# A change to a kernel

A Trainium2 kernel in raw Bass. Each change is traced through the code before it is run; then its result is given, and at the end why.

## The inputs

The reference program's inputs, by name, type and shape:

~~~text
x: float32 [6250, 128]
src: int32 [100000]
dst: int32 [100000]
edge_attr_16: float32 [100000, 16]
edge_attr_64: float32 [100000, 64]
edge_type_16: int32 [100000]
edge_weight: float32 [100000]
node_vec: float32 [6250]
L0_gnn_W_rel: float32 [3, 16, 128, 128]
L0_gnn_b_rel: float32 [3, 128]
L0_gnn_W_loop: float32 [3, 128, 128]
L0_gnn_W_gat: float32 [3, 128, 128]
L0_gnn_attn_l: float32 [3, 4, 32]
L0_gnn_attn_r: float32 [3, 4, 32]
L0_gnn_b_gat: float32 [3, 128]
L0_gnn_W_fuse: float32 [256, 128]
L0_gnn_b_fuse: float32 [128]
L0_gnn_W_gate: float32 [129, 128]
L0_gnn_b_gate: float32 [128]
L1_gnn_W1: float32 [128, 128]
L1_gnn_b1: float32 [128]
L1_gnn_g1: float32 [128]
L1_gnn_bt1: float32 [128]
L1_gnn_We1: float32 [256, 128]
L1_gnn_be1: float32 [128]
L1_gnn_We2: float32 [128, 1]
L1_gnn_be2: float32 [1]
L1_gnn_Wn1: float32 [128, 128]
L1_gnn_bn1: float32 [128]
L1_gnn_Wn2: float32 [128, 1]
L1_gnn_bn2: float32 [1]
L1_gnn_Wg: float32 [256, 128]
L1_gnn_bg: float32 [128]
L1_gnn_g2: float32 [128]
L1_gnn_bt2: float32 [128]
L2_gnn_W_lin: float32 [128, 128]
L2_gnn_W_edge: float32 [128, 16]
L2_gnn_att_src: float32 [1, 4, 32]
L2_gnn_att_dst: float32 [1, 4, 32]
L2_gnn_att_edge: float32 [1, 4, 32]
L2_gnn_bias: float32 [128]
L2_gnn_ln_gamma: float32 [128]
L2_gnn_ln_beta: float32 [128]
L3_gnn_Wt: float32 [1, 64]
L3_gnn_bt: float32 [64]
L3_gnn_Wq1: float32 [128, 128]
L3_gnn_bq1: float32 [128]
L3_gnn_Wk1: float32 [128, 128]
L3_gnn_bk1: float32 [128]
L3_gnn_Wv1: float32 [128, 128]
L3_gnn_bv1: float32 [128]
L3_gnn_We1: float32 [128, 128]
L3_gnn_Wskip1: float32 [128, 128]
L3_gnn_bskip1: float32 [128]
L3_gnn_Wq2: float32 [128, 128]
L3_gnn_bq2: float32 [128]
L3_gnn_Wk2: float32 [128, 128]
L3_gnn_bk2: float32 [128]
L3_gnn_Wv2: float32 [128, 128]
L3_gnn_bv2: float32 [128]
L3_gnn_We2: float32 [128, 128]
L3_gnn_Wskip2: float32 [128, 128]
L3_gnn_bskip2: float32 [128]
~~~

## The kernel

This version passes the check below. Parts that the changes do not touch are left out, as marked.

~~~python
from contextlib import ExitStack
import concourse.bass as bass
from concourse import mybir
F32 = mybir.dt.float32
BF16 = mybir.dt.bfloat16
I32 = mybir.dt.int32
U32 = mybir.dt.uint32
ALU = mybir.AluOpType
ACT = mybir.ActivationFunctionType
AX = mybir.AxisListType.X
P = 128
NODES, EDGES, D = 6250, 100000, 128
RELS, HEADS, DH = 16, 4, 32
# ... lines 14 to 23 left out
GPS = 4
ST = GPS * GT
NGROUPS = (EDGES + NBINS * (GE - 1)) // GE
NSUPER = -(-NGROUPS // GPS)
NGROUPS = NSUPER * GPS
# ... lines 29 to 31 left out
RING = 4
# ... lines 33 to 40 left out
    def __init__(self, engine, sem, start=0):
        self.engine, self.sem, self.start, self.n = engine, sem, start, 0
# ... lines 43 to 64 left out
    engine.nop(nofuse=True)
# ... lines 66 to 97 left out
        before = list(self.g.seen)
# ... lines 99 to 152 left out
def attention_sources(g, name, inp, w_z, flip_w, w_src, w_dst, layer=None):
    a, nc = g.a, g.nc
    rel = layer is not None
# ... lines 156 to 734 left out
def superblock_pairs(engine, step):
    step((0, 0), None)
    for s in range(RING):
        step(after((0, s)), (0, s))
    full = (NSUPER - 1) // RING
    with engine.Fori(1, full) as q:
        for s in range(RING):
            step(after((q, s)), (q, s))
    for s in range(NSUPER - 1 - RING * full):
        step(after((full, s)), (full, s))
    step(None, (full, NSUPER - 1 - RING * full))
def number(qs):
    return qs[0] * RING + qs[1]
def after(qs):
    return (qs[0] + (qs[1] + 1) // RING, (qs[1] + 1) % RING)
def tiles_of(u):
    return bass.ds(u * ST, ST)
def load_bin(engine, g, u, k):
    return engine.value_load(g.bin_row[0:1, bass.ds(u * GPS + k, 1)], min_val=0, max_val=NBINS - 1)
def load_bins(engine, g, u):
    return [load_bin(engine, g, u, k) for k in range(GPS)]
def make_onehot(v, g, u, onehot, onehot_made, place1=None):
    place1 = g.place1[:, :] if place1 is None else place1
    v.tensor_tensor(onehot[:, :, :], place1.unsqueeze(1).to_broadcast([P, ST, P]),
                    g.places[:, tiles_of(u)].unsqueeze(2).to_broadcast([P, ST, P]), ALU.is_equal
                    ).then_inc(onehot_made, 1)
def gather_rows(pool, g, table, index, ring, rows, ring_kept, sums_made, gathered):
# ... lines 762 to 764 left out
    def one(q, s, more=True):
        u = q * TURN + s
        hold(pool, sums_made, GPS * (u - R + 1))
# ... lines 768 to 785 left out
def attention_edges(g, name, table, index, scored_edges=False, conv=None):
# ... lines 787 to 789 left out
    A0 = 0 if conv is None and not scored_edges else Z
    ACC0 = D - Z + A0
    with Pass(g, name) as p:
# ... lines 793 to 796 left out
        onehot = [p.buffer(f"onehot{s}", (P, ST, P)) for s in range(RING)]
        if conv is None:
# ... lines 799 to 813 left out
        (ring_kept, onehot_made, onehot_flipped, flipped_kept, dst_spread, score_made, score_turned, rising_made, top_made,
         fall_made, top_turned, arg_made, weight_made, weight_kept, rate_made, sums_scaled, rows_weighted, sums_made, sums_taken,
         chain, cleared) = (p.semaphore(n) for n in (
             "ring_kept", "onehot_made", "onehot_flipped", "flipped_kept", "dst_spread", "score_made", "score_turned",
# ... lines 818 to 820 left out
        if conv is not None:
# ... lines 822 to 829 left out
        place_b, weight_b = g.bank[2][:, P:2 * P], g.bank[2][:, 2 * P:2 * P + ST * HEADS]
# ... lines 831 to 836 left out
        with nc.Block() as block:
# ... lines 838 to 841 left out
            def _(sp):
                if conv is not None:
                    sp.dma_start(w_e[:, :], a[f"L3_gnn_We{conv}"]).then_inc(w_in, 16)
                def load(q, s):
                    u = q * 2 + s
                    if conv is not None:
# ... lines 848 to 861 left out
            def _(pe):
                if conv is not None:
                    pe.wait_ge(w_in, 16)
                def flip_onehot(n):
                    u, s = number(n), n[1]
                    hold(pe, flipped_kept, u)
                    if conv is None:
# ... lines 869 to 871 left out
                    else:
                        pe.wait_ge(onehot_made, u + 1)
                        hold(pe, half_taken, 2 * u)
                        for j in range(ST):
                            ins = pe.transpose(flip_b[:, j * P:(j + 1) * P], onehot[s][:, j, :], g.ident[:, :])
                    ins.then_inc(onehot_flipped, 1)
                def spread_dst(n, bins):
                    u, s = number(n), n[1] % 2
                    pe.wait_ge(flipped_kept, u + 1)
                    hold(pe, score_made, u)
                    for j in range(ST):
                        ins = pe.matmul(dst_b[:, j * 3 * HEADS:(j + 1) * 3 * HEADS], flippedT[s][:, j, :],
                                        dst_parts(g)[:, bass.ds(bins[j // GT], 1), 0:3 * HEADS]
                                        .rearrange("p b c -> p (b c)"), start=True, stop=True)
                    ins.then_inc(dst_spread, 1)
                def spread_half(n, half, bins):
                    u, s = number(n), n[1] % 2
# ... lines 889 to 892 left out
                    for j in range(ST // 2):
                        tile = half * (ST // 2) + j
                        pe.matmul(flip_b[:, j * P:(j + 1) * P], flippedT[s][:, tile, :],
                                  g.dst[:, bass.ds(bins[tile // GT], 1), :].rearrange("p b c -> p (b c)"),
# ... lines 897 to 900 left out
                def turn_scores(n):
                    u, s = number(n), n[1] % 2
# ... lines 903 to 907 left out
                def turn_top(m):
                    u, s = number(m), m[1] % 2
                    pe.wait_ge(fall_made, u + 1)
                    hold(pe, arg_made, u)
                    hold(pe, rate_made, u)
                    park(pe)
                    for j in range(ST):
                        pe.transpose(top_b[:, j * HEADS:(j + 1) * HEADS], top[s][:, j * P:(j + 1) * P],
                                     g.ident[0:HEADS, 0:HEADS])
                    pe.matmul(fall_b, fall[:, 0:1].to_broadcast([HEADS, P]), g.ident[0:HEADS, 0:HEADS],
                              start=True, stop=True).then_inc(top_turned, 1)
                def sum_group(o, k):
                    u, s = number(o), o[1]
                    if k == 0:
                        pe.wait_ge(rows_weighted, u + 1)
                        pe.wait_ge(weight_kept, u + 1)
                        hold(pe, sums_taken, GPS * u)
                    if k == 3:
                        pe.wait_ge(sums_taken, GPS * u + 1)
                    for j in range(k * GT, (k + 1) * GT):
                        ins = pe.matmul(sum_b[k % 3], onehot[s][:, j, :], rows[s][:, j, A0:W],
                                        start=j == k * GT, stop=j == (k + 1) * GT - 1)
                    ins.then_inc(sums_made, 1)
                def step(n, m, o):
                    bins = []
                    if o:
                        for k in range(GPS - 1):
                            sum_group(o, k)
                    if n:
                        flip_onehot(n)
                        bins += [load_bin(pe, g, number(n), k) for k in range(GPS)]
                    if o:
                        sum_group(o, 3)
                    if n and conv is None:
                        spread_dst(n, bins)
                    if n and conv is not None:
                        spread_half(n, 0, bins)
                    if m:
                        turn_top(m)
                    if n and conv is not None:
                        spread_half(n, 1, bins)
                    if n:
                        turn_scores(n)
                superblocks(pe, step)
            @block.scalar
            def _(act):
                def narrow_ahead(n):
                    act.wait_ge(onehot_made, number(n) + 1)
                    hold(act, onehot_flipped, number(n))
                    act.activation(narrow[:, :, :].rearrange("p t c -> p (t c)"),
                                   onehot[n[1]][:, :, :].rearrange("p t c -> p (t c)"), ACT.Copy
                                   ).then_inc(narrow_made, 1)
                def step(n, m, o):
                    if n:
                        u, s = number(n), n[1] % 2
                        act.wait_ge(onehot_flipped, u + 1)
                        if conv is None:
                            hold(act, dst_spread, u - 1)
                        else:
                            hold(act, half_ready, 2 * (u - 1))
                        act.activation(flippedT[s][:, :, :].rearrange("p t c -> p (t c)"),
                                       narrow_b[:, :] if conv is None else flip_b[:, :], ACT.Copy).then_inc(flipped_kept, 1)
                    if m:
                        u, s = number(m), m[1]
                        act.wait_ge(top_turned, u + 1)
                        hold(act, sums_scaled, u - 1)
                        act.activation(rate[s % 2][:, :], fall_b, ACT.Exp).then_inc(rate_made, 1)
                        act.wait_ge(arg_made, u + 1)
                        hold(act, rows_weighted, u)
                        act.activation(weight_b, arg[:, :, :].rearrange("p t h -> p (t h)"), ACT.Exp).then_inc(weight_made, 1)
                        act.activation(zrows(s)[:, :, :, DH], arg[:, :, :], ACT.Exp).then_inc(weight_kept, 1)
                    if n and conv is None:
                        narrow_ahead(after(n))
                if conv is None:
                    narrow_ahead((0, 0))
                superblocks(act, step)
            @block.vector
            def _(v):
                v.memset(top[1][:, :], 0.0).then_inc(cleared, 1)
                v.tensor_copy(place_b, g.place1[:, :]).then_inc(cleared, 1)
                v.wait_ge(cleared, 2)
                LA = 3 if scored_edges else 2
                LB = 0
# ... lines 991 to 997 stand in the diff
                        v.wait_ge(gathered[s], seen[s] + 16 * ST * (n[0] + 1))
                    tiles = slice(half * (ST // 2), (half + 1) * (ST // 2))
                    v.wait_ge(half_ready, 2 * u + half + 1)
                    e = flip_b[:, 512:1024].rearrange("p (t c) -> p t c", c=D)
                    qd = flip_b[:, 0:512].rearrange("p (t c) -> p t c", c=D)
                    kr = rows[s][:, tiles, 0:D]
                    zr = zrows(s)[:, tiles, :, 0:DH]
                    v.tensor_tensor(zr, zr, e.rearrange("p t (h c) -> p t h c", h=HEADS), ALU.add)
                    c.link(v.tensor_tensor(kr, kr, e, ALU.add))
                    v.tensor_tensor(kr, kr, qd, ALU.mult).then_inc(half_taken, 1)
                def scan_up(m):
                    u, s = number(m), m[1] % 2
                    v.wait_ge(score_turned, u + 1)
                    v.wait_ge(fresh_in[s], loads(m))
                    v.tensor_tensor_scan(score_b[0:HEADS, :], fresh[s][:, 0:SLOTS_SB], score_b[0:HEADS, :],
                                         top[1 - s][:, SLOTS_SB - 1:SLOTS_SB], ALU.add, ALU.max).then_inc(rising_made, 1)
                def scan_down(m):
                    u, s = number(m), m[1] % 2
                    hold(v, top_turned, u - 1)
                    v.wait_ge(rising_made, u + 1)
                    v.tensor_tensor_scan(top[s][:, ::-1], fresh[s][:, SLOTS_SB:0:-1], score_b[0:HEADS, ::-1], -BIG,
                                         ALU.add, ALU.max).then_inc(top_made, 1)
                def find_fall(m):
                    u, s = number(m), m[1] % 2
                    v.wait_ge(top_made, u + 1)
                    hold(v, top_turned, u)
                    v.tensor_scalar(fall[:, :], top[1 - s][:, SLOTS_SB - 1:SLOTS_SB], top[s][:, 0:1], 0.0,
                                    ALU.subtract, ALU.min).then_inc(fall_made, 1)
                def subtract_top(m):
                    u, s = number(m), m[1]
                    v.wait_ge(rate_made, u + 1)
                    hold(v, weight_kept, u)
                    v.tensor_tensor(arg[:, :, :].rearrange("p t h -> p (t h)"),
                                    score[s % 2][:, :, :].rearrange("p t h -> p (t h)"), top_b, ALU.subtract
                                    ).then_inc(arg_made, 1)
                def make_score(n, c):
                    u, s = number(n), n[1]
                    sc = score[s % 2][:, :, :]
                    if conv is not None:
                        v.wait_ge(half_taken, 2 * u + 2)
                        v.tensor_reduce(sc, rows[s][:, :, 0:D].rearrange("p t (h c) -> p t h c", h=HEADS), AX, ALU.add
                                        ).then_inc(score_made, 1)
                        return
                    v.wait_ge(gathered[s], seen[s] + 16 * ST * (n[0] + 1))
                    v.wait_ge(dst_spread, u + 1)
                    c.link(v.tensor_reduce(spread[:, :, :].rearrange("p t h -> p (t h)"),
                                           dst_b.rearrange("p (b k) -> p b k", k=3), AX, ALU.add))
                    c.link(v.tensor_tensor(sc, zrows(s)[:, :, :, DH], spread[:, :, :], ALU.add))
                    if scored_edges:
                        c.link(v.tensor_tensor(sc, sc, g.edge_score[:, tiles_of(u), :], ALU.add))
                    v.scalar_tensor_tensor(sc, sc, 0.2, sc, ALU.mult, ALU.max).then_inc(score_made, 1)
                def weigh_rows(m):
                    u, s = number(m), m[1]
                    v.wait_ge(weight_made, u + 1)
                    zr = zrows(s)[:, :, :, 0:DH]
                    v.tensor_tensor(zr, zr, weight_t.unsqueeze(3).to_broadcast([P, ST, HEADS, DH]), ALU.mult
                                    ).then_inc(rows_weighted, 1)
                def scale_sums(o, c, bins):
                    u, s = number(o), o[1] % 2
                    az = g.acc[:, bass.ds(bins[0], 1), D:D + ZW].rearrange("p b (h z) -> p (b h) z", h=HEADS)
                    v.wait_ge(rate_made, u + 1)
                    c.link(v.scalar_tensor_tensor(factor[:, :], rate[s][:, :], g.hot[:, bass.ds(u, 1)],
                                                  g.cold[:, bass.ds(u, 1)].to_broadcast([P, HEADS]), ALU.mult, ALU.add))
                    hold(v, sums_taken, GPS * u)
                    v.tensor_tensor(az, az, factor[:, :].unsqueeze(2).to_broadcast([P, HEADS, HZ]), ALU.mult
                                    ).then_inc(sums_scaled, 1)
                def add_sums(o, k, bins):
                    u = number(o)
                    v.wait_ge(sums_made, GPS * u + k + 1)
                    if k == 0:
                        v.wait_ge(sums_scaled, u + 1)
                    hold(v, sums_taken, GPS * u + k)
                    part = g.acc[:, bass.ds(bins[k], 1), ACC0:D + ZW].rearrange("p b c -> p (b c)")
                    v.tensor_tensor(part, part, sum_b[k % 3], ALU.add).then_inc(sums_taken, 1)
                def step(n, m, o):
                    if o is None:
                        start = LA if m else 0
                    else:
                        start = 2 * LA + LB + number(o) * (LA + LB + LC)
                        if m is None:
                            start -= LA
                    c = Chain(v, chain, start)
# ... lines 1080 to 1091 stand in the diff
                    if o:
# ... lines 1093 to 1109 stand in the diff
                        if o:
                            add_sums(o, 3, bins)
                        if m:
                            weigh_rows(m)
                        if n:
                            onehot_ahead(after(n))
                    assert c.n == (LA if n else 0) + (LB if m else 0) + (LC if o else 0)
                onehot_ahead((0, 0))
                superblocks(v, step)
def plain_sums(g):
    return g.acc[:, :, :].rearrange("p b c -> p (b c)")[:, 0:NBINS * D].rearrange("p (b c) -> p b c", c=D)
def gated_edges(g):
    a, nc = g.a, g.nc
    W = 2 * D + 1
    with Pass(g, "edges1") as p:
        ring = p.buffer("ring", (P, 2 * RING * ST), U32)
        sums = plain_sums(g)
        spare = g.acc[:, :, :].rearrange("p b c -> p (b c)")[:, NBINS * D:]
        rows = [spare[:, s * ST * W:(s + 1) * ST * W].rearrange("p (t c) -> p t c", c=W) for s in range(RING - 1)]
        rows.append(p.buffer("rows3", (P, ST, W))[:, :, :])
        onehot = [p.buffer(f"onehot{s}", (P, ST, P)) for s in range(RING)]
        flippedT = p.buffer("onehotT", (P, ST, P))
        we2, be2 = p.buffer("we2", (P, D)), p.buffer("be2", (P, 1))
        dot, gate = p.buffer("dot", (P, ST)), p.buffer("gate", (P, ST))
        wt, bt = p.buffer("wt", (P, 64)), p.buffer("bt", (P, 64))
        feat = [p.buffer(f"feat{s}", (P, ST, P)) for s in range(2)]
        rel, half_pi = p.buffer("rel", (P, ST)), p.buffer("half_pi", (P, 1))
        room = g.edge_score[:, :, :].rearrange("p t h -> p (t h)")
        featT = room[:, 0:2 * ST * P].rearrange("p (s c) -> p s c", s=2)
        turns, angle = (room[:, at:at + ST * 64].rearrange("p (t k) -> p t k", t=ST)
                        for at in (2 * ST * P, 2 * ST * P + ST * 64))
        gathered, seen = g.gathered, p.gathers_before()
        message_in = [p.semaphore(f"message_in{s}") for s in range(2)]
        feat_out = [p.semaphore(f"feat_out{s}") for s in range(2)]
        (ring_kept, onehot_made, onehot_flipped, flipped_kept, dst_spread, dot_made, gate_made, rows_weighted,
         sums_made, sums_taken, chain, loaded, angle_made, cos_made, feat_flipped, featT_kept) = (
             p.semaphore(n) for n in (
                 "ring_kept", "onehot_made", "onehot_flipped", "flipped_kept", "dst_spread", "dot_made", "gate_made",
                 "rows_weighted", "sums_made", "sums_taken", "chain", "weights_in", "angle_made", "cos_made",
                 "feat_flipped", "featT_kept"))
        flip_b, dst_b, feat_b, sum_b = g.bank[0], g.bank[1], g.bank[2], [g.bank[3][:, 0:D], g.bank[3][:, 512:512 + D]]
        rec = g.rec.rearrange("(t p) r -> p t r", p=P)
        with nc.Block() as block:
            @block.gpsimd
            def _(pool):
                gather_rows(pool, g, g.table1, g.src_idx, ring, rows, ring_kept,
                            sums_made, gathered)
            @block.sync
            def _(sp):
                load_row(sp, we2, a["L1_gnn_We2"].rearrange("k o -> (o k)"), loaded)
                load_row(sp, be2, a["L1_gnn_be2"], loaded)
                load_row(sp, wt, a["L3_gnn_Wt"].rearrange("o k -> (o k)"), loaded)
                load_row(sp, bt, a["L3_gnn_bt"], loaded)
                def load(q, s):
                    u = q * 2 + s
                    hold(sp, feat_flipped, u - 1)
                    park(sp)
                    sp.dma_start(feat[s][:, :, 64:128], rec[:, bass.ds(u * ST, ST), 0:64]).then_inc(message_in[s], 16)
                def store(q, s):
                    u = q * 2 + s
                    sp.wait_ge(featT_kept, u + 1)
                    park(sp)
                    sp.dma_start(g.edge_feat[:, bass.ds(u * (ST * P), ST * P)], featT[:, s, :]
                                 ).then_inc(feat_out[s], 16)
                load(0, 0)
                load(0, 1)
                store(0, 0)
                with sp.Fori(0, NSUPER // 2 - 1) as q:
                    load(q + 1, 0)
                    store(q, 1)
                    load(q + 1, 1)
                    store(q + 1, 0)
                store(NSUPER // 2 - 1, 1)
                for s in range(2):
                    sp.wait_ge(feat_out[s], 16 * NSUPER // 2)
            @block.tensor
            def _(pe):
                def step(n, o):
                    if n:
                        u, s = number(n), n[1] % 2
                        bins = [load_bin(pe, g, u, 0)]
                        pe.wait_ge(onehot_made, u + 1)
                        hold(pe, flipped_kept, u)
                        for j in range(ST):
                            ins = pe.transpose(flip_b[:, j * P:(j + 1) * P], onehot[n[1]][:, j, :], g.ident[:, :])
                        ins.then_inc(onehot_flipped, 1)
                        bins.append(load_bin(pe, g, u, 1))
                    if o:
                        sum_group(o, 0)
                    if n:
                        bins.append(load_bin(pe, g, u, 2))
                    if o:
                        sum_group(o, 1)
                    if n:
                        bins.append(load_bin(pe, g, u, 3))
                    if n:
                        pe.wait_ge(flipped_kept, u + 1)
                        hold(pe, dot_made, u)
                        for j in range(ST):
                            ins = pe.matmul(dst_b[:, j * P:(j + 1) * P], flippedT[:, j, :],
                                            g.dst[:, bass.ds(bins[j // GT], 1), :].rearrange("p b c -> p (b c)"),
# ... lines 1211 to 1223 left out
                def sum_group(o, k):
                    u, s = number(o), o[1]
                    if k == 0:
                        pe.wait_ge(rows_weighted, u + 1)
                    hold(pe, sums_taken, GPS * u + k - 1)
                    for j in range(k * GT, (k + 1) * GT):
                        ins = pe.matmul(sum_b[k % 2], onehot[s][:, j, :], rows[s][:, j, 0:D],
# ... lines 1231 to 1234 left out
            def _(act):
                act.wait_ge(loaded, 64)
                act.wait_ge(chain, 1)
                def step(n, o):
                    if not n:
                        return
                    u, s = number(n), n[1] % 2
# ... lines 1242 to 1257 left out
            def _(v):
# ... lines 1259 to 1263 left out
                def ahead(n):
                    hold(v, sums_made, GPS * (number(n) - RING + 1))
                    make_onehot(v, g, number(n), onehot[n[1]], onehot_made)
                def take(o, k, bins):
                    u = number(o)
                    v.wait_ge(sums_made, GPS * u + k + 1)
                    acc = sums[:, bass.ds(bins[k], 1), :].rearrange("p b c -> p (b c)")
                    v.tensor_tensor(acc, acc, sum_b[k % 2], ALU.add).then_inc(sums_taken, 1)
                    v.wait_ge(sums_taken, GPS * u + k + 1)
                def step(n, o):
                    if o:
                        u, s = number(o), o[1]
# ... lines 1276 to 1279 left out
                        bins = load_bins(v, g, u)
                    if n:
                        u, s = number(n), n[1]
# ... lines 1283 to 1291 left out
                    if o:
                        take(o, 0, bins)
# ... lines 1294 to 1299 left out
                    if o:
                        take(o, 1, bins)
# ... lines 1302 to 1309 left out
                    if o:
                        take(o, 2, bins)
# ... lines 1312 to 1316 left out
                    if o:
                        take(o, 3, bins)
                    if n:
                        ahead(after(n))
# ... lines 1321 to 1325 left out
def program(nc, a, out):
    ctx = ExitStack()
    with ctx:
# ... lines 1329 to 1336 left out
        bank = [ctx.enter_context(nc.psum_tensor(f"bank{i}", [P, 1024], F32)) for i in range(4)]
# ... lines 1338 to 1352 left out
        before = sb("before", [P, P])
# ... lines 1354 to 1403 left out
        with ExitStack() as ph:
# ... lines 1405 to 1419 left out
            gnum = tb("gnum", [110, GPS])
            gcmp = tb("gcmp", [110, GPS, NBINS])
            gbin, gbin_i = tb("gbin", [110, GPS]), tb("gbin_i", [110, GPS], I32)
            gnum_i = tb("gnum_i", [110, GPS], I32)
# ... lines 1424 to 1450 left out
            with nc.Block() as block:
# ... lines 1452 to 1479 left out
                def _(pool):
                    pool.iota(gnum_i[:, :], [[1, GPS]], base=0, channel_multiplier=GPS).then_inc(gnum_made, 1)
# ... lines 1482 to 1489 left out
                def _(v):
# ... lines 1491 to 1526 left out
                    c.link(v.tensor_tensor(gcmp[:, :, :], last[0:110, :].unsqueeze(1).to_broadcast([110, GPS, NBINS]),
                                           gnum[:, :].unsqueeze(2).to_broadcast([110, GPS, NBINS]), ALU.is_le))
# ... lines 1529 to 1767 left out
        with ExitStack() as ph:
# ... lines 1769 to 1772 left out
            bins, bins_before = tb("bins", [NSUPER, GPS], I32), tb("bins_before", [NSUPER, GPS], I32)
            new, new_bin = tb("new", [NSUPER, SLOTS_SB]), tb("new_bin", [NSUPER, GPS])
# ... lines 1775 to 1781 left out
            with nc.Block() as block:
                @block.sync
                def _(sp):
# ... lines 1785 to 1787 left out
                    sp.dma_start(bins[:, :], bins_d[1:NGROUPS + 1].bitcast(I32).rearrange("(p g) -> p g", p=NSUPER)
# ... lines 1789 to 1819 left out
                def _(v):
# ... lines 1821 to 1825 left out
                    c.link(v.tensor_tensor(new_bin[:, :], bins[:, :], bins_before[:, :], ALU.not_equal))
                    at = new[:, :].rearrange("p (k q) -> p k q", k=GPS)[:, :, 0]
# ... lines 1828 to 1835 left out
        g.nc, g.a, g.out, g.sem, g.bank, g.rec, g.edge_feat = nc, a, out, sem, bank, rec, edge_feat
# ... lines 1837 to 1858 left out
        attention_edges(g, "edges31", table3, src_idx, conv=1)
        conv_close(g, last=False)
        conv_sources(g, 2, h)
        attention_edges(g, "edges32", table3, src_idx, conv=2)
# ... lines 1863 to 1885 left out
~~~

## The check

Each version is built for the chip and then run in the instruction-level simulator with its race detector on. The run must end, and the outputs must be finite and agree with the reference within bounds. A version can fail by a data race, a semaphore race, a deadlock, NaN or inf, wrong values, a read of memory that it has not written, or a refusal by the build. The simulator fills memory that was never written with NaN and refuses most reads of bytes that still belong to an earlier tile.

## Change 1, to the kernel above

~~~diff
--- before.py
+++ after.py
@@ -991,7 +991,7 @@
                 LC = 1
                 def onehot_ahead(n):
                     hold(v, sums_made, GPS * (number(n) - RING + 1))
-                    make_onehot(v, g, number(n), onehot[n[1]], onehot_made, place_b)
+                    make_onehot(v, g, number(n), onehot[n[1]], onehot_made, place_b if conv is None else None)
                 def convolve_half(n, half, c):
                     u, s = number(n), n[1]
                     if half == 0:
@@ -1080,12 +1080,13 @@
                     if m:
                         scan_up(m)
                     if o:
-                        bins = load_bins(v, g, number(o))
+                        bins = [load_bin(v, g, number(o), k) for k in range(2)]
                         scale_sums(o, c, bins)
                         add_sums(o, 0, bins)
                     if m:
                         scan_down(m)
                     if o:
+                        bins += [load_bin(v, g, number(o), k) for k in range(2, GPS)]
                         add_sums(o, 1, bins)
                     if m:
                         find_fall(m)
@@ -1093,17 +1094,17 @@
                         add_sums(o, 2, bins)
                     if n and conv is not None:
                         convolve_half(n, 0, c)
+                        onehot_ahead(after(n))
                     if m and conv is not None:
                         subtract_top(m)
                     if o and conv is not None:
                         add_sums(o, 3, bins)
-                    if m and conv is not None:
-                        weigh_rows(m)
                     if n and conv is not None:
-                        onehot_ahead(after(n))
                         convolve_half(n, 1, c)
                     if n:
                         make_score(n, c)
+                    if m and conv is not None:
+                        weigh_rows(m)
                     if conv is None:
                         if m:
                             subtract_top(m)
~~~

### Trace

1. The hunks, in order, all in the Vector stream of `attention_edges`:
- Hunk 1: for conv passes `make_onehot` gets `None`, so it reads `g.place1` in place of the PSUM view `place_b`.
- Hunk 2: `load_bins` is split; bins 0 and 1 load before `scale_sums`, bins 2 and 3 before `add_sums(o, 1, bins)`. Touches `g.bin_row`.
- Hunk 3a: for conv, `onehot_ahead(after(n))` moves up to follow `convolve_half(n, 0, c)`, ahead of `subtract_top(m)` and `add_sums(o, 3, bins)`. Touches `onehot`, `onehot_made`, `sums_made`.
- Hunk 3b: for conv, `weigh_rows(m)` moves to after `make_score(n, c)`. Touches `zrows`, bank 2, `weight_made`, `rows_weighted`.

2. Hunk 1. Who writes `g.place1`? The writing lines are left out. Its existing reader in this block is `v.tensor_copy(place_b, g.place1[:, :])`, before any step, so the bytes are written before the first new read. Both inputs of the `is_equal` are now SBUF tensors broadcast over `P` partitions from partition 0, so they start in one quadrant. The Trainium skill, page "VectorE: DVE Perf Modes", asks for exactly that of two SBUF inputs. Sharing the port with GpSimd costs time only.

3. Hunk 2. `scale_sums` uses `bins[0]`; `add_sums(o, 0)` uses `bins[0]`; `bins +=` runs before `add_sums(o, 1)`, so indices 2 and 3 exist when used. The index `u * 4 + k` is unchanged, and four values are still loaded per step.

4. Step roles. `superblocks` is left out. From the chain starts (`LA if m else 0`, then `2 * LA + LB + number(o) * ...`), n = t, m = t-1, o = t-2.

5. Hunk 3a, overwrite of the slot. At step t the call makes onehot u = t+1 into slot (t+1) % 4, after `hold(v, sums_made, 4 * (t - 2))`.
- t = 0: slot 1, threshold -8, first use of the slot.
- t = 3: slot 0, threshold 4. PE has finished the four groups of superblock 0, the last readers of `onehot[0]`.
- t = 50: slot 3, threshold 192, covering superblock 47, whose slot is 3.
- Last n: the extra onehot `after(n)` has the same index and wait as before.

Could PE's transposes of superblock t-3 still be reading the slot? `v.wait_ge(half_ready, 2 * u + half + 1)` at step t-3 already lies behind them.

6. Can that hold block in its new place? `add_sums(o, 3)` of step t-1 has o = t-3 and waited for `sums_made >= 4(t-3)+4 = 4(t-2)`. The hold is already met. The earlier `onehot_made` increment keeps its count and order. PE's flip of t+1 still needs `hold(pe, half_taken, 2 * u)`, which is 2t+2, raised by `convolve_half(t, 1)`. So `flip_b` is not overwritten early.

7. Hunk 3b, deadlock question. `weigh_rows(t-1)` now follows `convolve_half(t, 1)` and `make_score(t)`. Do these depend on `rows_weighted >= t`?
- PE waits for it in `sum_group(o, 0)` at PE step t+1 (o = t-1, `u + 1` = t).
- `half_ready` 2t+2 comes from `spread_half(t, 1)` in PE step t, which is earlier.
- PE step t begins with `rows_weighted >= t-1`, given at the end of Vector step t-1.
- `turn_top(t-1)` needs `fall_made >= t`, raised by `find_fall` early in Vector step t.
- ACT step t: `hold(act, rows_weighted, u)` with u = t-1, met by Vector step t-1. ACT step t+1 needs t, raised at the end of Vector step t.

For t = 1: `weigh_rows(0)` waits `weight_made >= 1`, which ACT gives after `arg_made >= 1` from `subtract_top(0)`, earlier in the step. The tail step with n = None that has an m still runs `subtract_top` then `weigh_rows`. No cycle forms.

8. Bank 2 question. `weight_b` and `place_b` lie in columns 128 to 256+4·ST of `g.bank[2]`. `weight_t` is defined in lines left out; its wait on `weight_made` points to `weight_b`. The ACT write for u sits between `arg_made >= u+1` and `weight_made`. The only instruction moved ahead of `subtract_top` is `make_onehot`, which for conv no longer touches PSUM. The read in `weigh_rows(t-1)` stays behind `weight_made >= t`, and ACT's next write is held by `rows_weighted >= t`. `find_fall(t)`, which releases `turn_top(t)`, still follows `weigh_rows(t-1)` in Vector order, as before. What else lives in bank 2 is left out. `turn_scores(t)` can now run beside `weigh_rows(t-1)`, since `score_made` rises first; it collides only if `score_b` shares that 2 KiB bank, and its definition is not printed.

9. Same-engine neighbours. `weigh_rows(m)` writes slot (t-1) % 4; `convolve_half` and `make_score` use slot t % 4, so they are disjoint. Its read of `zr`, written by `convolve_half(t-1, ·)`, is behind `half_taken >= 2t`, waited in `make_score(t-1)`. The PE reader waits on both `rows_weighted` and `weight_kept`. `make_onehot` writes only `onehot`. The chain count is unchanged: two links in the halves and one in `scale_sums`, matching LA = 2 and LC = 1.

10. Weighing. The printed lines show no fault. The riskiest new access is the later PSUM read in `weigh_rows`, closed against ACT by `hold(act, rows_weighted, u)`. The remaining doubt is PE's `turn_scores` overlapping it, on a layout left out. The forecast is a pass.

Verdict before the run: it passes the check (chance of passing: 77 in 100).

### Result

The version passed the check. It also gave the right result on a Trainium2 chip.

## Why change 1 passed

A near version failed with a data race:

~~~text
PsumBankConflict: PSUM bank conflict (core 0): DVE READ(bank2) and the earlier Activation READ(bank2) both use PSUM bank 4, partitions 0-31, and nothing orders them: the earlier instruction is Activation instruction #3372 and engine DVE is only synchronized with Activation instructions through #3371.
Prior Instruction I-26098 : ACT Activation wait:S[edges31_top_turned]>=1 out=[dt.float32@edges31_rate0_set:[[4, 128], [1, 4]]] in=[dt.float32@bank2_set+32:[[1024, 128], [1, 4]], 0, 1, 0] func=ActivationFunctionType.Exp  update:S[edges31_rate_made]++1
[cut]
~~~

From that version to this one:

~~~diff
--- before.py
+++ after.py
@@ -992,5 +992,5 @@
                 def onehot_ahead(n):
                     hold(v, sums_made, GPS * (number(n) - RING + 1))
-                    make_onehot(v, g, number(n), onehot[n[1]], onehot_made, place_b)
+                    make_onehot(v, g, number(n), onehot[n[1]], onehot_made, place_b if conv is None else None)
                 def convolve_half(n, half, c):
                     u, s = number(n), n[1]
~~~

The weak point was moving `onehot_ahead(after(n))` ahead of `subtract_top(m)` in conv passes. In the unchanged kernel `make_onehot` reads `place_b = g.bank[2][:, P:2 * P]`, columns 128 to 255 of `bank2`. That read came after `v.wait_ge(rate_made, u + 1)` in `subtract_top` and `v.wait_ge(weight_made, u + 1)` in `weigh_rows`, which kept it behind ACT's accesses to that bank. After the move, neither wait for the current `m` precedes it.

The message names I-26098, `act.activation(rate[s % 2][:, :], fall_b, ACT.Exp)`, under `top_turned>=1`, so superblock 0. It reads four columns from `bank2_set+32`. A 2 KiB bank holds 512 fp32 columns, so column 32 and columns 128 to 255 share bank 4. The DVE instruction is cut from the message; it is likely the `is_equal` of `make_onehot`, the one line that differs.

The rule stands in the Trainium skill, page "PSUM — Partial Sum Buffer": two engines on one bank and quadrant at once collide, reads against reads and disjoint columns included. The message agrees.

`place_b if conv is None else None` keeps the change right: conv passes fall back to `g.place1`, and the moved call no longer reads `bank2`. With `conv is None` the call still reads `place_b`, after `subtract_top` and `weigh_rows`, where both waits hold. The near version on the chip: not run.

The trace in hindsight. Step 8 decided it: the instruction moved ahead of `subtract_top` "no longer touches PSUM" for conv. It weighed ACT's write of `weight_b`; the access that the near version hit was ACT's read of `fall_b`. Step 10 ranked the read in `weigh_rows` as riskiest, not the moved `make_onehot`.



Step 2 took `g.place1` and `g.places` as SBUF, step 4 inferred the roles in `superblocks`, and step 8 took `weight_t` for a view of `weight_b`; all three rest on left-out lines. The message places `fall_b` at column 32 of `bank2`. The pass with the race detector settles the doubt over `turn_scores` beside `weigh_rows` for the check; where `score_b` lies stays unprinted.

To carry over. When a Vector instruction with a PSUM operand moves earlier, list the waits it passes and check every other engine's access to the same 2 KiB bank, reads and disjoint columns included. A constant copied into PSUM counts as such an operand.
